# A change to a kernel

A Trainium2 kernel in raw Bass. Each change is traced through the code before it is run; then its result is given, and at the end why.

## The inputs

From the reference program:

~~~python
kernel_name = 'mk_gnn_resnorm_d2_gnn_r8_c187a4'
~~~

The reference program's inputs, by name, type and shape:

~~~text
x: float32 [12500, 64]
src: int32 [200000]
dst: int32 [200000]
edge_attr_16: float32 [200000, 16]
L0_gnn_W1: float32 [144, 64]
L0_gnn_b1: float32 [64]
L0_gnn_W2: float32 [144, 64]
L0_gnn_b2: float32 [64]
L0_gnn_W3: float32 [144, 64]
L0_gnn_b3: float32 [64]
L1_gnn_W1: float32 [64, 64]
L1_gnn_b1: float32 [64]
L1_gnn_W2: float32 [64, 64]
L1_gnn_b2: float32 [64]
~~~

## The kernel

This version passes the check below. Parts that the changes do not touch are left out, as marked.

~~~python
import itertools
from contextlib import ExitStack
import concourse.bass as bass
from concourse import mybir
F32 = mybir.dt.float32
BF16 = mybir.dt.bfloat16
FP8 = mybir.dt.float8e4
FP16 = mybir.dt.float16
U8 = mybir.dt.uint8
I32 = mybir.dt.int32
ALU = mybir.AluOpType
ACT = mybir.ActivationFunctionType
AX = mybir.AxisListType
LAYERS = 5
LN1, GCN1, LN2 = 2, 3, 4
def bass_gnn_resnorm(nc, x, src, dst, edge_attr, W, b, out):
    N, D = x.shape
    E, ED = edge_attr.shape
    P = 128
    TILES = 8
    GROUP = TILES * P
    GROUPS = -(-E // GROUP)
    GROUPS += GROUPS % 2
    WINDOW = 128
    WINDOWS = -(-N // WINDOW)
    FULL = E // GROUP
    TAIL = (E - FULL * GROUP) // TILES
    TURN = 112
    TURNS = 4
    BATCH = TURN * TURNS
    BATCHES = -(-N // BATCH)
    NODES = max(BATCHES * BATCH, N - 1 + WINDOW, WINDOWS * WINDOW)
    EXTRA = ED + 1
    PARTS = 3
    PART_AT = (0, EXTRA, EXTRA + ED)
    WIDE = EXTRA + 2 * ED
    ROW = PARTS * D
    EPS = 1e-5
    DENSE = 20
    SCATTERED = (DENSE * BATCH * E // N - GROUP) // (2 * GROUP) * 2
    LOOSE = GROUPS - SCATTERED
    BLOCKS = -(-N // P)
    CHUNKS = 7
    CHUNK = BLOCKS // CHUNKS
    SLOTS = 4
    HALF = BATCHES // 2
    HALF_GROUPS = GROUPS // 2
    assert FULL == GROUPS - 1 and TAIL * TILES + FULL * GROUP == E and BATCHES % 2 == 0
    assert BLOCKS == CHUNK * CHUNKS and BLOCKS * P == BATCHES * BATCH and BATCHES == 4 * CHUNKS
    LINE = SCATTERED * GROUP // P
    HALO = 40
    NEAR_HALO = 4
    NOWHERE = (1 << 14) - 1
    STRIDE = 16
    SAMPLES = LINE // STRIDE
    UPPER = -(-DENSE * BATCH // 512)
    assert LINE % STRIDE == 0
    SPAN = 4
    BINS = BATCH // SPAN
    PER_WINDOW = 16
    WIDTH = SPAN * PER_WINDOW
    COLUMNS = BLOCKS * SPAN
# ... lines 63 to 68 stand in the diff
        return min(GROUPS, -(-((batch + 1) * BATCH * E // N) // GROUP) + 2)
    def groups_needed(batch):
        return 0 if batch < DENSE - 1 else need_abs(batch) - SCATTERED
    LATE = ((DENSE - 1) // 4, CHUNKS - 1)
    EARLY = tuple(c for c in range(CHUNKS) if c not in LATE)
    STORE_STEP = (4, 3, 6, 4, 6)
    class Plan:
        pass
    first_plan, later_plan = Plan(), Plan()
    LAG = 10
    first_plan.span = POSITIONS + LAG
    later_plan.span = POSITIONS
    first_plan.chunk_at = [None] * LAG + [(d, c) for d in range(DENSE) for c in range(CHUNKS)]
    later_plan.chunk_at = ([(0, c) for c in EARLY] + [(1, c) for c in EARLY] + [(0, c) for c in LATE]
                           + [(1, c) for c in LATE] + [(d, c) for d in range(2, DENSE) for c in range(CHUNKS)])
    first_plan.group_at = [4 + i * (first_plan.span - 18) // (LOOSE - 1) for i in range(LOOSE)]
    later_plan.group_at = [10 + i * (POSITIONS - 13) // (LOOSE - 1) for i in range(LOOSE)]
    for plan in (first_plan, later_plan):
        plan.group_of = {q: i for i, q in enumerate(plan.group_at)}
        assert len(plan.group_of) == LOOSE
        plan.opens = {d: min(q for q, at in enumerate(plan.chunk_at) if at and at[0] == d) for d in range(DENSE)}
        plan.closes = {d: max(q for q, at in enumerate(plan.chunk_at) if at and at[0] == d) for d in range(DENSE)}
        plan.number = [sum(1 for at in plan.chunk_at[:q] if at) for q in range(plan.span)]
    UNITS = []
    for t in range(first_plan.span):
        if t < SCATTERED:
            UNITS.append((t, t, None))
        if t in first_plan.group_of:
            UNITS.append((t, SCATTERED + first_plan.group_of[t], first_plan.group_of[t]))
    assert sorted(g for _, g, _ in UNITS) == list(range(GROUPS))
    UNIT_OF_GROUP = {g: u for u, (_, g, _) in enumerate(UNITS)}
    EDGE_UNIT_AT = {t: u for u, (t, _, i) in enumerate(UNITS) if i is None}
    LOOSE_UNIT_AT = {t: u for u, (t, _, i) in enumerate(UNITS) if i is not None}
    ADDS_AFTER = list(itertools.accumulate(1 if i is None else 3 for _, _, i in UNITS))
    def units_needed(batch):
        return [UNIT_OF_GROUP[g] for g in range(SCATTERED if batch >= DENSE else 0, need_abs(batch))]
    def first_adds(batch):
        return ADDS_AFTER[max(units_needed(batch))]
    first_plan.start, later_plan.start = {}, {}
    ready = {}
    for batch in range(BATCHES):
        sums = max(UNITS[u][0] for u in units_needed(batch)) + 1
        ready[batch] = max(sums, first_plan.closes[batch] + 1) if batch < DENSE else sums
    at = 0
    for batch in sorted(range(BATCHES), key=lambda batch: ready[batch]):
        at = max(ready[batch], at + 4)
        first_plan.start[batch] = at
    for batch in range(BATCHES):
        later_plan.start[batch] = later_plan.closes[batch] + 1 if batch < DENSE else 0
        if groups_needed(batch):
            later_plan.start[batch] = max(later_plan.start[batch],
                                          later_plan.group_at[groups_needed(batch) - 1] + 1)
    for plan in (first_plan, later_plan):
        plan.order = sorted(range(BATCHES), key=lambda batch: plan.start[batch])
    PLANS = [first_plan] + [later_plan] * (LAYERS - 1)
    def trail(layer):
        return max(PLANS[layer].start.values()) + STORE_STEP[layer] + 3 - PLANS[layer].span
    TURN_AT = {CHUNKS * d - 3: d for d in range(1, DENSE)}
    with ExitStack() as ctx:
        def sb(name, shape, dt=F32):
            return ctx.enter_context(nc.sbuf_tensor(name, shape, dt))
        def pb(name):
            return ctx.enter_context(nc.psum_tensor(name, [P, 512], F32))
        def sem(name):
            return ctx.enter_context(nc.semaphore(name))
        table_x = nc.dram_tensor("table_x", (BATCHES * BATCH, ROW), BF16).ap()
        table_a = nc.dram_tensor("table_a", (BATCHES * BATCH, ROW), BF16).ap()
        table_b = nc.dram_tensor("table_b", (BATCHES * BATCH, ROW), BF16).ap()
        matrix = nc.dram_tensor("matrix", (DENSE * P, CHUNKS * PIECE), U8).ap()
        key_dram = nc.dram_tensor("key_dram", (SCATTERED * GROUP + P,), F32)
        cut_dram = nc.dram_tensor("cut_dram", (UPPER * P,), I32).ap()
        least_dram = nc.dram_tensor("least_dram", (1, GROUPS), F32).ap()
        wide_dram = nc.dram_tensor("wide_dram", (1, GROUPS), F32).ap()
        broken_dram = nc.dram_tensor("broken_dram", (1, P), F32).ap()
        tables = [table_x, table_a, table_b, table_a, table_b]
        key_flat = key_dram.ap()
        key_rows = key_flat.rearrange("(e o) -> e o", o=1)
        sums_own = sb("sums_own", [P, NODES])
        edge_resid = sb("edge_resid", [P, NODES])
        parts = sb("parts", [P, BLOCKS, ROW], BF16)
# ... lines 149 to 154 left out
        row_parts = sb("row_parts", [P, 2, TILES, ROW], BF16)
# ... lines 156 to 174 left out
        assert CHUNK * D == 2 * BATCH
# ... lines 176 to 249 left out
        pair_bank = [ctx.enter_context(nc.psum_tensor(f"pair{k}", [P, 2, 512], F32)) for k in range(2)]
# ... lines 251 to 255 left out
        names = ("dst_in group_in line_in weights_in const const_i cleared prep least_out least_in "
                 "near_ready onehot_ready summed added group_done edge_spread edge_rest edge_split "
                 "counts_used dense_added far_onehot far_summed far_added far_prep "
# ... lines 259 to 265 left out
        S = {n: sem(n) for n in names}
# ... lines 267 to 274 left out
        def before(layer, layers=range(LAYERS)):
# ... lines 276 to 287 left out
        class Way:
# ... lines 289 to 292 left out
            def first(self, layer):
# ... lines 294 to 308 left out
        UNEVEN, EVEN = Way(True), Way(False)
# ... lines 310 to 328 left out
        LOAD_SLOT = [j % 2 if j < POSITIONS else j % SLOTS for j in range(LAYERS * POSITIONS)]
        LOAD_AFTER, LOAD_COUNT = [], []
        for j, slot in enumerate(LOAD_SLOT):
            earlier = [i for i in range(max(0, j - 2 * SLOTS), j) if LOAD_SLOT[i] == slot]
            LOAD_AFTER.append(earlier[-1] if earlier else None)
            LOAD_COUNT.append(sum(1 for i in range(j + 1) if LOAD_SLOT[i] == slot))
# ... lines 335 to 342 left out
        def table_chunk(table, c):
            return table[c * CHUNK * P:(c + 1) * CHUNK * P, :].rearrange("(b l) d -> l b d", l=P)
        block = ctx.enter_context(nc.Block())
        @block.sync
        def _(sp):
# ... lines 348 to 422 left out
            def store_of(layer):
                def store(n, k, nodes, last):
# ... lines 425 to 431 left out
                    else:
                        first = (BATCHES - 1) * BATCH
                        whole = (N - first) // TURN
                        rest = N - first - whole * TURN
                        sp.dma_start(out[first:first + whole * TURN, :].rearrange("(q p) d -> p q d", p=TURN),
# ... lines 437 to 439 left out
            def counts_load(j):
                layer, number = divmod(j, POSITIONS)
                batch, c = [at for at in PLANS[layer].chunk_at if at][number]
                slot = LOAD_SLOT[j]
                if LOAD_AFTER[j] is not None:
                    sp.wait_ge(S["counts_used"], LOAD_AFTER[j] + 1)
# ... lines 446 to 448 left out
                elif LOAD_AFTER[j] is None:
                    for k in range(2):
                        sp.wait_ge(window_stored[k], 16 * len(range(k, BUILT, 2)))
                rows = matrix[batch * P:(batch + 1) * P, :].rearrange("l (v s) -> l v s", v=CHUNKS)
                sp.dma_start(counts[:, slot, :].bitcast(U8).rearrange("p (v s) -> p v s", v=CHUNKS),
                             rows[:, :, c * CHUNK * WIDTH:(c + 1) * CHUNK * WIDTH]).then_inc(counts_landed[slot], 16)
            def window_store(w):
                batch, v = divmod(w, CHUNKS)
                sp.wait_ge(S["evicted"], PER_WINDOW // 2 * (w + 1))
                sp.dma_start(matrix[batch * P:(batch + 1) * P, v * PIECE:(v + 1) * PIECE],
                             counts[:, 2 + w % 2, :].bitcast(U8)).then_inc(window_stored[w % 2], 16)
            def parts_load(layer, c):
                for k, value in enumerate(stores_of(layer - 1, batches_of(c))):
                    reach(sp, stored[k], value)
                sp.dma_start(parts[:, c * CHUNK:(c + 1) * CHUNK, :], table_chunk(tables[layer], c)
# ... lines 464 to 492 left out
            with sp.If(is_uneven < 1):
# ... lines 494 to 496 left out
                for layer in range(LAYERS):
                    plan = PLANS[layer]
                    for q in range(plan.span):
# ... lines 500 to 502 left out
                        if layer == 0:
                            first_attributes(q)
                            if q < BUILT:
                                window_store(q)
                        at = q + (2 if layer == 0 else SLOTS)
                        until = layer * POSITIONS + (plan.number[at] + 1 if at < plan.span else
# ... lines 509 to 515 left out
                        if layer < LAYERS - 1 and c in EARLY:
                            sp.wait_ge(S["counts_used"], layer * POSITIONS + plan.number[q] + 1)
# ... lines 518 to 524 left out
        def _(pool):
# ... lines 526 to 544 left out
            def gather_uneven(layer):
                def gather_group(g, k):
                    gathers = layer * HALF_GROUPS + (g // 2 if isinstance(g, int) else (g - k) // 2)
                    reach_alone(pool, fetched[k], gathers * 16 + 16)
                    reach_alone(pool, S["group_done"], UNEVEN.first(layer) + g - 1)
# ... lines 550 to 561 left out
            with pool.If(is_uneven < 1):
# ... lines 563 to 591 left out
                for layer in range(1, LAYERS):
                    for k in range(2):
                        reach(pool, stored[k], 16 * layer * HALF)
                    for i in range(LOOSE):
                        pool.wait_ge(S["summed"], EVEN.first(layer) + i - 1)
                        gather(layer, i % 2, lambda j: index_all[:, i, j:j + 1])
        @block.scalar
        def _(act):
# ... lines 600 to 675 left out
            def load_x(c):
                first, last = c * CHUNK * P, min((c + 1) * CHUNK * P, N)
                whole, rest = divmod(last - first, P)
                act.dma_start(table_in[c % 4][:, 0:whole, :],
                              x[first:first + whole * P, :].rearrange("(b l) d -> l b d", l=P)
# ... lines 681 to 686 left out
            for c in range(CHUNKS):
                blocks = slice(c * CHUNK, (c + 1) * CHUNK)
                act.wait_ge(x_landed[c % 4], x_loads(c))
                act.copy(parts[:, blocks, 0:D], table_in[c % 4]).then_inc(S["x_high"], 1)
                for q in range(4):
                    first, last = c * CHUNK + q * 4, min(c * CHUNK + q * 4 + 4, (c + 1) * CHUNK)
                    act.wait_ge(S["x_turned"], c * 4 + q + 1)
                    act.copy(edge_resid[D:2 * D, first * P:last * P],
                             x_banks[q][0:D, 0:(last - first) * P]).then_inc(S["x_taken"], 1)
# ... lines 696 to 714 left out
            with act.If(is_uneven < 1):
                spread = spread_edges(S["summed"])
                def evict(number):
                    w, i = divmod(number, PER_WINDOW // 2)
                    to = counts[:, 2 + w % 2, :].rearrange("p (b g i c) -> p i b g c", b=BLOCKS, i=2, c=SPAN)
                    act.wait_ge(S["bin_done"], 2 * number + 2)
                    if i == 0:
                        reach(act, window_stored[w % 2], 16 * (w // 2))
                    act.copy(to[:, :, :, i, :],
                             pair_bank[number % 2][:, :, 0:COLUMNS].rearrange("p i (b c) -> p i b c", c=SPAN),
                             saturate=False).then_inc(S["evicted"], 1)
                def late_parts(layer, c):
                    act.wait_ge(S["counts_used"], layer * POSITIONS)
                    for k, value in enumerate(stores_of(layer - 1, batches_of(c))):
                        reach(act, stored[k], value)
                    act.dma_start(parts[:, c * CHUNK:(c + 1) * CHUNK, :], table_chunk(tables[layer], c)
                                  ).then_inc(parts_landed[c], 16)
                spread(0, 0)
                for t in range(first_plan.span):
                    steps_at(stages(EVEN, 0), first_plan, t)
                    if t < BUILT:
                        for i in range(2):
                            evict(t * PER_WINDOW // 2 + i)
# ... lines 738 to 740 left out
                    if t < BUILT:
                        for i in range(2, 8):
                            evict(t * PER_WINDOW // 2 + i)
# ... lines 744 to 756 left out
        def _(dve):
# ... lines 758 to 800 left out
            def then(ins):
                ins.then_inc(S["line_done"], 1)
# ... lines 803 to 879 left out
            for (first, nodes), (last, _) in zip(floors, floors[1:] + [(GROUPS, 0)]):
                dve.memset(floor_f[:, first:last], float(nodes)).then_inc(S["floor"], 1)
# ... lines 882 to 888 left out
            for c in range(CHUNKS):
                blocks = slice(c * CHUNK, (c + 1) * CHUNK)
# ... lines 891 to 920 left out
            def add(way, layer, g, k):
                held = g if layer is None else way.adds(layer) + g * 2
                reach(dve, S["summed"], (0 if layer is None else way.first(layer)) + g + 1)
# ... lines 924 to 938 left out
            def add_far(layer, g):
                per = 2 if layer is None else 3
                held = g + 1 if layer is None else UNEVEN.adds(layer) + g * 2 + 2
                first = 0 if layer is None else UNEVEN.first(layer)
                wide = dve.value_load(wide_row[0:1, bass.ds(g, 1)], min_val=0, max_val=1)
                with dve.If(wide > 0):
# ... lines 945 to 966 left out
                    reach(dve, S["group_done"], first + g + 1)
# ... lines 968 to 987 left out
            def uneven_group(layer):
                def group(g, k):
                    hot_group(S["group_done"], UNEVEN.first(layer) + g, g, k)
# ... lines 991 to 1101 left out
            with dve.If(is_uneven < 1):
                done = [0]
                def next_step(ins):
                    ins.then_inc(S["decode_step"], 1)
# ... lines 1106 to 1111 left out
                def decode(d):
# ... lines 1113 to 1117 left out
                    first = d * BINS % P
                    middle = min(BINS, P - first)
                    for begin, end, of in ((0, middle, first), (middle, BINS, first - P)):
                        if begin < end:
                            next_step(dve.scalar_tensor_tensor(
                                out=outside[:, begin:end], in0=bin_i[:, begin:end], scalar=-float(of),
                                in1=count_16[:, begin:end], op0=ALU.add, op1=ALU.not_equal))
                    next_step(dve.scalar_tensor_tensor(out=lane_f[d % 2], in0=outside, scalar=float(2 * P),
                                                       in1=lane_i, op0=ALU.mult, op1=ALU.add))
                def hot_bin(t, i):
                    d, v = divmod(t, CHUNKS)
                    b = v * PER_WINDOW + i
                    number = t * PER_WINDOW + i
                    slot = number % RING
                    reach(dve, S["bin_done"], number - RING + 1)
                    dve.tensor_scalar(ring[:, slot, 0:P], count_16[:, :], lane_f[d % 2][:, b:b + 1], None,
                                      ALU.is_equal).then_inc(S["bin_hot"], 1)
                    dve.tensor_scalar(ring[:, slot, P:P + COLUMNS], iota_x[:, :], x_f[d % 2][:, b:b + 1], None,
                                      ALU.is_equal).then_inc(S["bin_hot"], 1)
                def four_bins(t, i):
                    if t < BUILT:
# ... lines 1139 to 1142 left out
                def add_dense(layer, batch, added):
# ... lines 1144 to 1146 left out
                    reach(dve, S["counts_used"], layer * POSITIONS + plan.number[plan.closes[batch]] + 1)
# ... lines 1148 to 1185 left out
                for layer in range(1, LAYERS):
                    last = PLANS[layer - 1]
                    for q in range(POSITIONS):
# ... lines 1189 to 1196 left out
                        if q + 1 in later_plan.group_of:
                            i = later_plan.group_of[q + 1]
                            hot_group(S["summed"], EVEN.first(layer) + i, SCATTERED + i, i % 2)
# ... lines 1200 to 1207 left out
        def _(pe):
            pe.wait_ge(S["const"], CONSTANTS)
            for c in range(CHUNKS):
                pe.wait_ge(x_landed[c % 4], x_loads(c))
                for q in range(4):
                    reach(pe, S["x_taken"], 4 * (c - 1) + q + 1)
                    blocks = range(q * 4, min(q * 4 + 4, CHUNK))
                    for i in blocks:
                        ins = pe.transpose(x_banks[q][0:D, (i - q * 4) * P:(i - q * 4 + 1) * P],
                                           table_in[c % 4][:, i, :], ident[:, :])
                    ins.then_inc(S["x_turned"], 1)
                if c == 1:
                    pe.wait_ge(S["hist_hot"], 2)
                    for i in range(SAMPLES):
                        ins = pe.matmul(pair_bank[0][:, 0, 0:UPPER], hot_low[:, i, :], hot_high[:, i, :],
                                        start=i == 0, stop=i == SAMPLES - 1)
                    ins.then_inc(S["hist_summed"], 1)
# ... lines 1225 to 1232 left out
            def edge_sums(bank, k, hot, column=0):
                for j in range(TILES):
                    ins = pe.matmul(bank[0:D, column:column + WINDOW], edge_bits[:, k, j * WIDE:j * WIDE + D], hot[:, j, :],
                                    start=j == 0, stop=j == TILES - 1)
                return ins
# ... lines 1238 to 1240 left out
            def low_sums(bank, k, hot, rows):
                for j in range(TILES):
                    column = slice((j % 2) * D, (j % 2 + 1) * D)
                    ins = pe.matmul(bank[column, 0:WINDOW], row_parts[:, rows, j, 2 * D:3 * D], hot[:, j, :],
                                    start=False, stop=j >= TILES - 2)
                return ins
# ... lines 1247 to 1251 left out
            def sum_far(layer, first, g, k):
# ... lines 1253 to 1259 left out
                reach(pe, S["summed"], first + g + 1)
                pe.sem_inc(S["group_done"], 1)
            def sums(layer):
                def group(g, k):
                    first = 0 if layer is None else UNEVEN.first(layer)
                    reach(pe, S["onehot_ready"], first + g + 1)
# ... lines 1266 to 1273 left out
                    sum_far(layer, first, g, k)
                return group
            def stages(way, layer):
# ... lines 1277 to 1305 left out
                        reach(pe, S["new_resid"], n - 1)
                    else:
                        reach(pe, S["result_ready"], base + way.freed(layer, n))
                    last = pe.matmul(conv[bank[k]][:, 0:BATCH], weights[:, layer, :], sums_own[:, nodes],
                                     start=True, stop=(layer >= GCN1))
                    if layer < GCN1:
                        last = pe.matmul(conv[bank[k]][:, 0:BATCH], edge_w[:, layer, :], edge_resid[0:WIDE, nodes],
                                         start=False, stop=True)
                    last.then_inc(S["conv_ready"], 1)
                def degree_and_convolve(n, k, nodes):
                    degree(n, k, nodes)
                    convolve(n, k, nodes)
                def centre(n, k, nodes):
                    reach(pe, S["scaled"], sq + n + 1)
                    pe.matmul(conv[bank[k]][:, 0:BATCH], center, r_stage[D:2 * D, k, :],
                              start=True, stop=True).then_inc(S["centered"], 1)
                    if layer == LN1:
                        degree(n, k, nodes)
                def variance(n, k, nodes):
                    reach(pe, S["squared"], sq + n + 1)
                    reach(pe, S["deg_held"], base + n + 1)
                    pe.matmul(side[bank[k]][:, 0:BATCH], mean, q_stage[D:2 * D, k, :],
                              start=True, stop=True).then_inc(S["variance"], 1)
                def turn_result(n, k, nodes):
                    reach_alone(pe, S["result_ready"], base + n + 1)
                    for q in range(TURNS):
                        ins = pe.transpose(side[bank[k]][0:TURN, q * D:(q + 1) * D], h_stage[:, k, q * TURN:(q + 1) * TURN],
                                           ident[0:D, 0:D])
                    ins.then_inc(S["turned_ready"], 1)
                return {0: {0: degree, 1: convolve, 2: turn_result},
                        1: {0: degree_and_convolve, 1: turn_result},
                        LN1: {0: convolve, 1: centre, 2: variance, 4: turn_result},
                        GCN1: {0: degree_and_convolve, 2: turn_result},
                        LN2: {0: degree_and_convolve, 2: centre, 3: variance, 5: turn_result}}[layer]
            is_uneven = pe.value_load(uneven[0:1, 0:1], min_val=0, max_val=1)
            with pe.If(is_uneven > 0):
                all_pairs(pe, sums(None), 0, GROUPS // 2)
                for layer in range(LAYERS):
                    if layer:
                        pe.wait_ge(S["result_ready"], before(layer))
                        pe.wait_ge(S["part_rest"], before(layer))
                    all_pairs(pe, sums(layer), 0, GROUPS // 2)
                    pe.wait_ge(S["sums_done"], layer + 2)
                    step_of = whole_phase(stages(UNEVEN, layer))
                    step_of(0)
                    rounds(pe, step_of, 1, HALF)
            with pe.If(is_uneven < 1):
                def turn_keys(d):
                    pe.wait_ge(S["key_landed"], 16 * (d + 1))
                    pe.transpose(low_bank[0][:, 3 * WINDOW:3 * WINDOW + BINS], key_tile[:, :], ident[0:BINS, 0:BINS]
                                 ).then_inc(S["key_turned"], 1)
                def sum_bin(t, i):
                    number = t * PER_WINDOW + i
                    pair = number // 2
                    slot = number % RING
                    if number % 2 == 0:
                        reach(pe, S["evicted"], pair - 1)
                    pe.wait_ge(S["bin_hot"], 2 * number + 2)
                    pe.matmul(pair_bank[pair % 2][:, number % 2, 0:COLUMNS], ring[:, slot, 0:P],
                              ring[:, slot, P:P + COLUMNS], start=True, stop=True).then_inc(S["bin_done"], 1)
                def chunk_high(layer, q, i):
                    batch, c = PLANS[layer].chunk_at[q]
                    slot = LOAD_SLOT[layer * POSITIONS + PLANS[layer].number[q]]
                    first = q == PLANS[layer].opens[batch] and i == 0
                    pe.matmul(dense_of(layer, batch), parts[:, c * CHUNK + i, 0:2 * D],
                              counts_of(slot, i), start=first, stop=False)
                def dense_of(layer, batch):
                    bank = dense_sum[0 if layer == 0 else (layer * DENSE + batch) % 2]
                    return bank[:, 0:BATCH].rearrange("p (v c) -> p v c", c=WIDTH)
                def counts_of(slot, i):
                    held = counts[:, slot, :].rearrange("p (v b c) -> p v b c", v=CHUNKS, b=CHUNK)
                    return held[:, :, i, :]
                def chunk_ready(layer, q):
                    plan = PLANS[layer]
                    batch, c = plan.chunk_at[q]
                    j = layer * POSITIONS + plan.number[q]
                    D0 = layer * DENSE + batch
                    if batch == 0:
                        reach(pe, parts_landed[c], 16 * layer)
                        pe.wait_ge(S["x_low"], c + 1)
# ... lines 1386 to 1401 stand in the diff
                    if t - 1 in EDGE_UNIT_AT:
                        reach(pe, S["added"], ADDS_AFTER[EDGE_UNIT_AT[t - 1]])
                    if t in TURN_AT:
                        turn_keys(TURN_AT[t])
                    if t in EDGE_UNIT_AT:
                        u = EDGE_UNIT_AT[t]
# ... lines 1408 to 1420 stand in the diff
                        i = UNITS[loose][2]
                        pe.wait_ge(S["decoded"], 1 + sum(1 for at in TURN_AT if at <= t))
                        pe.wait_ge(S["onehot_ready"], loose + 1)
                        pe.wait_ge(S["edge_split"], loose + 1)
                        if i:
# ... lines 1426 to 1433 stand in the diff
                def position(layer, q):
                    chunk_ready(layer, q)
                    for i in range(CHUNK):
                        chunk_high(layer, q, i)
                    if q in later_plan.group_of:
                        g = later_plan.group_of[q]
                        k = g % 2
                        pe.wait_ge(S["onehot_ready"], EVEN.first(layer) + g + 1)
                        reach(pe, S["added"], EVEN.adds(layer) + max(2 * g - 2, 0))
                        pe.wait_ge(landed[k], (layer * LOOSE // 2 + g // 2 + 1) * TILES * 16)
                        high_sums(window[k], k, onehot[:, k, :, :], k)
                    chunk_low(layer, q)
                    if q in later_plan.group_of:
                        low_sums(window[k], k, onehot[:, k, :, :], k).then_inc(S["summed"], 1)
                turn_keys(0)
                for t in range(first_plan.span):
                    first_position(t)
                    steps_at(stages(EVEN, 0), first_plan, t)
                pe.wait_ge(S["evicted"], BUILT * PER_WINDOW // 2)
                for layer in range(1, LAYERS):
                    last = PLANS[layer - 1]
                    for q in range(POSITIONS):
                        position(layer, q)
                        if q < trail(layer - 1):
                            steps_at(stages(EVEN, layer - 1), last, last.span + q)
                        steps_at(stages(EVEN, layer), later_plan, q)
                for q in range(trail(LAYERS - 1)):
                    steps_at(stages(EVEN, LAYERS - 1), later_plan, POSITIONS + q)
WEIGHT_LOADS = 2 * (3 * 6 + 2 * 3)
CONSTANTS = 12
_INS = ["x", "src", "dst", "edge_attr_16"] + [f"L0_gnn_{n}{i}" for i in (1, 2, 3) for n in "Wb"] \
    + [f"L1_gnn_{n}{i}" for i in (1, 2) for n in "Wb"]
def kernel(**inputs):
    import numpy as _np
    import concourse.bacc as _bacc
    from concourse import mybir as _mybir
    from concourse.bass_utils import run_bass_kernel_spmd as _run
    nc = _bacc.Bacc("TRN2", target_bir_lowering=False, num_devices=1)
    arrays, args = {}, []
    for name in _INS:
        a = _np.ascontiguousarray(inputs[name])
        arrays[f"in_{name}_dram"] = a
        args.append(nc.dram_tensor(f"in_{name}_dram", a.shape, _mybir.dt.from_np(a.dtype), kind="ExternalInput").ap())
    out = nc.dram_tensor("out_dram", inputs["x"].shape, _mybir.dt.float32, kind="ExternalOutput").ap()
    bass_gnn_resnorm(nc, *args[:4], args[4::2], args[5::2], out)
    r = _run(nc, [arrays], core_ids=[0])
    return r.results[0]["out_dram"]
~~~

## The check

Each version is built for the chip and then run in the instruction-level simulator with its race detector on. The run must end, and the outputs must be finite and agree with the reference within bounds. A version can fail by a data race, a semaphore race, a deadlock, NaN or inf, wrong values, a read of memory that it has not written, or a refusal by the build. The simulator fills memory that was never written with NaN and refuses most reads of bytes that still belong to an earlier tile. The race detector takes semaphore waits and drains, with what follows from them, as order. Queue order serves between TensorE's matmuls and transposes, except in the row-tile case below; on another engine it does not order a compute instruction's write after an earlier compute instruction's read, whatever the distance. It also counts as data races, when nothing orders them, two engines on one PSUM bank and 32-partition quadrant, reads included; two matmuls from different row tiles of one tiling mode into one bank and quadrant; and two Pool instructions in which different Q7 cores both read or both write the same 16 partitions, the cores being counted from each operand's start partition. A wait on an engine's compute instruction covers its earlier compute instructions. Most reads of SBUF or PSUM bytes last written under another tensor's name are refused, padding included.

## Change 1, to the kernel above

~~~diff
--- before.py
+++ after.py
@@ -63,6 +63,9 @@
     PIECE = BLOCKS * WIDTH
     RING = 6
     BUILT = DENSE * CHUNKS
+    FIRST_BINS = 2
+    def bins_at(slot):
+        return FIRST_BINS + 1 + slot * (PER_WINDOW - FIRST_BINS) // (CHUNK + CHUNK // 2)
     assert CHUNKS * WIDTH == BATCH and COLUMNS <= 512
     POSITIONS = DENSE * CHUNKS
     def need_abs(batch):
@@ -1386,16 +1389,17 @@
                     pe.wait_ge(counts_landed[LOAD_SLOT[j]], LOAD_COUNT[j] * 16)
                     if q == plan.opens[batch]:
                         reach(pe, S["dense_added"], 2 * (D0 if layer == 0 else max(D0 - 1, DENSE)))
-                def chunk_low(layer, q):
+                def chunk_low(layer, q, begin=0, end=CHUNK):
                     plan = PLANS[layer]
                     batch, c = plan.chunk_at[q]
                     slot = LOAD_SLOT[layer * POSITIONS + plan.number[q]]
-                    for i in range(CHUNK):
+                    for i in range(begin, end):
                         column = slice((i % 2) * D, (i % 2 + 1) * D)
                         ins = pe.matmul(dense_of(layer, batch)[column, :, :], parts[:, c * CHUNK + i, 2 * D:3 * D],
                                         counts_of(slot, i), start=False,
                                         stop=q == plan.closes[batch] and i >= CHUNK - 2)
-                    ins.then_inc(S["counts_used"], 1)
+                    if end == CHUNK:
+                        ins.then_inc(S["counts_used"], 1)
                 def first_position(t):
                     has_chunk = first_plan.chunk_at[t] is not None
                     reach(pe, S["decoded"], 1 + sum(1 for at in TURN_AT if at < t))
@@ -1408,13 +1412,20 @@
                         pe.wait_ge(S["onehot_ready"], u + 1)
                         pe.wait_ge(S["edge_split"], u + 1)
                         edge_sums(window[0], u % 2, onehot[:, u % 2, :, :], 2 * WINDOW).then_inc(S["summed"], 1)
-                    for i in range(PER_WINDOW):
-                        if t < BUILT:
+                    bins = iter(range(PER_WINDOW if t < BUILT else 0))
+                    def bins_until(number):
+                        for i in itertools.islice(bins, max(number - bins_done[0], 0)):
                             sum_bin(t, i)
-                        if has_chunk and i == PER_WINDOW - CHUNK:
-                            chunk_ready(0, t)
-                        if has_chunk and i >= PER_WINDOW - CHUNK:
-                            chunk_high(0, t, i - (PER_WINDOW - CHUNK))
+                            bins_done[0] += 1
+                    bins_done = [0]
+                    bins_until(FIRST_BINS)
+                    if has_chunk:
+                        chunk_ready(0, t)
+                        for i in range(CHUNK):
+                            bins_until(bins_at(i))
+                            chunk_high(0, t, i)
+                    else:
+                        bins_until(PER_WINDOW)
                     loose = LOOSE_UNIT_AT.get(t)
                     if loose is not None:
                         k = loose % 2
@@ -1426,8 +1437,11 @@
                             reach(pe, S["added"], ADDS_AFTER[LOOSE_UNIT_AT[first_plan.group_at[i - 1]]])
                         pe.wait_ge(landed[i % 2], (i // 2 + 1) * TILES * 16)
                         high_sums(window[0], k, onehot[:, k, :, :], i % 2)
-                    if has_chunk:
-                        chunk_low(0, t)
+                    for i in range(0, CHUNK, 2):
+                        bins_until(bins_at(CHUNK + i // 2))
+                        if has_chunk:
+                            chunk_low(0, t, i, i + 2)
+                    bins_until(PER_WINDOW)
                     if loose is not None:
                         low_sums(window[0], k, onehot[:, k, :, :], i % 2)
                         edge_sums(window[0], k, onehot[:, k, :, :], WINDOW).then_inc(S["summed"], 1)
~~~

### Trace

1. Hunks in order.
- Hunk 1 adds `FIRST_BINS = 2` and `bins_at(slot)`, which are build-time numbers only.
- Hunk 2 gives `chunk_low` a range `begin, end` and makes the `counts_used` increment conditional. It touches the `dense_sum` bank, `parts`, `counts`.
- Hunk 3 replaces the 16-trip loop that mixed `sum_bin` and `chunk_high`. It touches `pair_bank`, `ring`, `bin_hot`, `bin_done`, `evicted`, and the place of `chunk_ready`.
- Hunk 4 spreads the remaining bins among pairs of `chunk_low`, after the loose unit's `high_sums` into `window[0]` and before its `low_sums`.

2. Sizes. `CHUNKS * WIDTH == BATCH` gives 7*64 = 448. `CHUNK * D == 2 * BATCH` gives 896, and the removed loop started its chunk part at `PER_WINDOW - CHUNK`, with 14 trips for CHUNK = 14 and D = 64. BLOCKS is 98 and COLUMNS 392. The divisor in `bins_at` is 14 + 7 = 21, so `bins_at(s) = 3 + 14*s//21`. Slots 0..13 give 3,3,4,5,5,6,7,7,8,9,9,10,11,11. Slots 14..20 give 12,13,13,14,15,15,16.

3. Does each bin get summed exactly once? `itertools.islice(bins, max(number - bins_done[0], 0))` computes its length once, before the body raises `bins_done[0]`. `islice` takes exactly that many and swallows no extra item. `bins_done` is bound after the `def` but before the first call. At t = 10: bins 0,1; then bin 2 before high 0; 11 bins are done after high 13; the low pairs bring 12, 13, 13, 14, 15, 15, 16. At t = 3 there is no chunk, so `bins_until(PER_WINDOW)` runs all 16 and later calls are empty. At t = 145 the iterator is `range(0)`, so every call is empty and the chunk still runs. Order within t stays 0..15, so `number`, `pair`, `slot` advance as before.

4. `counts_used`. The calls are (0,2), (2,4), ... (12,14). Only the last has `end == CHUNK`, so one increment per position remains, attached to the last low matmul. `position` uses the default `end=CHUNK`. The first call at t = 10 has begin 0, i = 0 selecting partitions 0:64, i = 1 selecting 64:128; parity is kept across calls. `stop` is still true for i = 12, 13 at the closing chunk. The release to SP and to `add_dense` still stands after all reads of that slot.

5. Accumulation bits. Can a bin in the middle spoil an open group? `sum_bin` has `start=True` and writes `pair_bank[pair % 2][:, number % 2, ...]`. Each pair tensor is [P, 2, 512] F32, two whole banks; 392 columns lie inside one. By the Trainium skill's PSUM page, `first_mm` clears only the bank holding its output. The dense group and the open `window[0]` group are in other banks as far as their names show; their allocation lines are left out. Both groups were already open side by side, and dense bits were already interleaved with bins. Every operand keeps K = 128, so no new row tile appears.

6. `chunk_ready` moves from after bin 2 to after bin 1. It can wait for `dense_added`, made by DVE. How far can DVE get with 2 bins of t done? `reach(dve, S["bin_done"], number - RING + 1)`: for bin 7 it needs 16t + 2, which holds. Bin 8 needs 16t + 3, formerly met and now not. DVE emits bins through `four_bins`, whose body is partly left out; its name gives stops after 3, 7, 11, 15. Reaching the stop after 11 needs 16t + 6, beyond the old 3 too. So at group boundaries the reachable set is the same, ending at bin 7. ACT gets `bin_done` 16t + 2, enough for its first evict, while its second needs 16t + 4; that is likewise the same with 2 or 3.

7. The loose unit's waits now come with 11 bins done, not 16. PE waits for `decoded`, `onehot_ready`, `edge_split`, `added`, `landed`. Could DVE be held short of `hot_group`? Bin 15 of t needs `bin_done` 16t + 10, and 16t + 11 are there. DVE can therefore issue all its bins of t and whatever follows them. Bin 0 of t+1 needs 16t + 11, also present. That side is clear.

8. The ACT side of the same waits. In position t, ACT evicts 0 and 1 (4 bins), runs lines 738 to 740, and evicts 2..7. Evict 7 needs `bin_done` 16t + 16, which PE reaches only after the loose waits. A loose spread in 738 to 740 needs 4 bins and is served; one placed after evict 7 would hang against `edge_split`. Those lines are left out. The printed break between evicts 1 and 2 fits work inserted early for the loose unit, but does not prove it.

9. PE's evict wait for the delayed bins: bin 12 is pair 8t + 6 and asks `evicted` 8t + 5, that is evicts through 8t + 4, needing `bin_done` 16t + 10. Met at 11. Bin 14 asks 8t + 6, needing 16t + 12, and bins 12 and 13 precede it. No circle is closed here.

10. `window[0]` as a bank conflict. At a t with both units, DVE's add of the edge unit reads `window[0]` after `summed`, and `high_sums` then writes that bank. The explicit `added` wait covers the previous loose unit only. Formerly the wait on bin 15's `bin_hot` also covered any DVE add issued before that bin; now only the wait on bin 10 and the wait on `onehot_ready` do. If the add stands ahead of bin 10 or ahead of the loose one-hot, order remains. The DVE layer 0 lines are left out. A comparable order is already needed at t+1: edge sums write `window[0]` with no `added` wait for loose unit t, so it must come through another wait. That does not settle the unit order on DVE.

11. `ring` reuse: DVE overwrites a slot only after `bin_done` covers its bin, and each `sum_bin` still increments on its own matmul. SP's `window_store` waits for `evicted` 8(t+1), reached after all 16 bins, and loads for t+2 follow it. PE's position t does not need window t, since chunks lag by 10. No new dependency cycle is formed.

12. End of position: all 16 bins precede `low_sums`, its `summed` increment and the stages, so engines waiting on `summed` or `counts_used` have the same bins behind them as before. At t < 10 the order is the old one.

13. Weighing. The arithmetic, the single increment and the ring margins (2 against 2, 11 against 10) all close. What stays open is the unseen place of ACT's loose spread (a hang) and of DVE's edge add (a bank conflict). The riskiest new access is `high_sums` into `window[0]` with five bins outstanding, ordered by `pe.wait_ge(S["onehot_ready"], loose + 1)`, if unit order holds on DVE. The forecast is a pass, with a hang as the nearest alternative.

Verdict before the run: it passes the check (chance of passing: 75 in 100).

### Result

The version failed with a data race.

~~~text
RaceCondition: Single-core race (core 0)
READ(row_parts) without proper synchronization with prior op WRITE(row_parts) that updates landed0 to 144, but this READ only waited on landed0 >= 128. The prior op is SDMA packets on SWDGE queue 0 (qPoolDynamic) engines 0,1,2,3,4,5,6,7,8,9,10,11,12,13,14,15 (#19 on engine 0).
Prior Instruction I-4059 :  PL DMACopy out=[dt.bfloat16@row_parts_set:[[3072, 128], [1, 192]]] in=[dt.bfloat16@table_x_set:[[192, 12544], [1, 192]], dt.int32@index_all_set+16:[[464, 128], [1, 1]], R[Pool_last_index_4057]] queue=qPoolDynamic mode=Copy oob_is_err=True cce_op=AluOpType.bypass single_packet=False ant_dge_precooked=False  update:S[landed0]+=16
Current Instruction I-41370 :  PE Matmult out=[dt.float32@window_set:[[512, 64], [1, 128]]] in=[dt.bfloat16@onehot_set:[[2048, 128], [1, 128]], dt.bfloat16@row_parts_set+128:[[3072, 128], [1, 64]]] start_tensor_calc=False stop_tensor_calc=False tile_size=(128, 64) tile_position=(0, 0) 
~~~

## Trying a fix

The read is `low_sums` of a loose unit, `row_parts` offset 128: slot 0, `j` = 0, column `2 * D`. The gather in flight reads `index_all` at 16, with 8 indices a group: `i` = 2, also slot 0, raising `landed0` to 144. The reading unit has `k` = 0 (`onehot` offset 0). Row 464 suggests LOOSE = 58, so `group_at` starts 4, 6; likely loose unit 0 is unit 5 and loose unit 1 is unit 8, the reader. Its rows are in slot 1, under `landed[1]`. Hunk 4's `for i in range(0, CHUNK, 2)` overwrites `i = UNITS[loose][2]` with 12, so `low_sums(..., i % 2)` always takes slot 0, whereas `high_sums` before the loop is right. The loop needs its own name; a longer wait would leave wrong rows. The `for i` over `chunk_high` precedes the assignment and is harmless.

~~~diff
--- before.py
+++ after.py
@@ -1438,8 +1438,8 @@
                         pe.wait_ge(landed[i % 2], (i // 2 + 1) * TILES * 16)
                         high_sums(window[0], k, onehot[:, k, :, :], i % 2)
-                    for i in range(0, CHUNK, 2):
-                        bins_until(bins_at(CHUNK + i // 2))
+                    for begin in range(0, CHUNK, 2):
+                        bins_until(bins_at(CHUNK + begin // 2))
                         if has_chunk:
-                            chunk_low(0, t, i, i + 2)
+                            chunk_low(0, t, begin, begin + 2)
                     bins_until(PER_WINDOW)
                     if loose is not None:
~~~

With `begin` as the loop name, `low_sums` again takes the slot that `high_sums` took, after the wait on `landed[i % 2]`, and odd loose units read their own rows. No count or wait changes, and the bins stay spread. The failure came before the chunks start at t = 10, so it may hide what steps 8 and 10 left open: a hang at ACT's loose spread, or DVE's edge add against `high_sums` in `window[0]`. A pass is likelier. Chance of passing: 80 in 100.

The patched version passed the check.

The run confirms that the rebound `i` was the fault: with `begin` as the loop name the check passes, though the patched version was not run on a chip. The patch cures the fault. It adds no wait and gives up nothing of the change; the bins stay spread, and no second place needs mending. LOOSE = 58 and the reader's unit number follow from the printed lines. No hunk was tested alone.

## Why change 1 failed

The deciding rule is that, where a DMA writes and TensorE reads, a semaphore wait must cover the write of the very bytes read. It comes from the check's message, and the Trainium skill's DMA page likewise makes the completion semaphore the ordering. Before the change nothing in `first_position` rebound `i` between `i = UNITS[loose][2]` and `low_sums`, so the wait and the read chose the same half. A chip would be harmed: odd groups would combine their one-hots with half 0's low parts, and a DMA may be overwriting these. That follows from the code; not run.

The trace in hindsight. Step 12 stopped short. Its statement "all 16 bins precede `low_sums`, its `summed` increment and the stages" is true of the order, but it left unexamined whether the arguments of the unchanged call still had their old values. Step 7 listed the wait on `landed` and step 10 followed `high_sums`, yet neither compared the half index there with the one in `low_sums`. Step 4 had even listed the calls up to (12,14).

Step 12's remark that at t < 10 "the order is the old one" is also true of the order, but misses the same point: the loop runs there too, even with no chunk. Step 13's riskiest access, `high_sums` into `window[0]`, was the wrong place. The hang in step 8 and the bank conflict in step 10 rest on lines that the patched version keeps, and it passed. The recounted bin schedule and ring margins hold.

To carry over. When a change puts a Python loop or another assignment between the binding of a name and a later unchanged use of it, check the value that the name has at that use, and that each read picks the same buffer half as the semaphore waited on.
